# Spreading the Pool engine's scatter of token rows into the expert-sorted buffer over the slots of the attention loop

A Trainium2 kernel in raw Bass, reviewed for correctness before it was run.

## The reference

~~~python
import numpy as np
import jax
import jax.numpy as jnp
def _softmax(x, axis=-1):
    return jax.nn.softmax(x, axis=axis)
def _gelu(x):
    return jax.nn.gelu(x, approximate=True)
def _silu(x):
    return jax.nn.silu(x)
def _sigmoid(x):
    return jax.nn.sigmoid(x)
def _layernorm(x, axis=-1, eps=1e-05):
    m = jnp.mean(x, axis=axis, keepdims=True)
    v = jnp.var(x, axis=axis, keepdims=True)
    return (x - m) / jnp.sqrt(v + eps)
def _scatter_add(tgt, idx, src, axis=0):
    return tgt.at[idx].add(src)
def _segment_sum(src, seg, n):
    return jax.ops.segment_sum(src, seg, n)
kernel_name = 'mk_macaron_d1_jaxref_r8_9aa959'
def setup_inputs(seed: int=0):
    np.random.seed(seed)
    _w = jnp.asarray
    def _L0_attn_setup():
        import jax, jax.numpy as jnp
        import numpy as np
        D_MODEL = 128
        N_HEAD = 16
        N_KV_HEAD = 4
        HEAD_DIM = D_MODEL // N_HEAD
        N_GROUP = N_HEAD // N_KV_HEAD
        ROPE_BASE = 10000.0
        ROPE_DIM = HEAD_DIM
        def _rope_tables(seq_len, dtype):
            half = ROPE_DIM // 2
            inv_freq = 1.0 / ROPE_BASE ** (jnp.arange(0, half, dtype=jnp.float32) * 2.0 / ROPE_DIM)
            pos = jnp.arange(seq_len, dtype=jnp.float32)
            freqs = pos[:, None] * inv_freq[None, :]
            return (jnp.cos(freqs).astype(dtype), jnp.sin(freqs).astype(dtype))
        def _apply_rope(t):
            S = t.shape[2]
            cos, sin = _rope_tables(S, t.dtype)
            half = ROPE_DIM // 2
            t1 = t[..., :half]
            t2 = t[..., half:ROPE_DIM]
            rot = jnp.concatenate([t1 * cos - t2 * sin, t1 * sin + t2 * cos], axis=-1)
            if ROPE_DIM < t.shape[-1]:
                rot = jnp.concatenate([rot, t[..., ROPE_DIM:]], axis=-1)
            return rot
        key = jax.random.key(seed)
        ks = jax.random.split(key, 5)
        B, S = (1, 512)
        sd = 1.0 / np.sqrt(D_MODEL)
        x = jax.random.normal(ks[0], (B, S, D_MODEL), dtype=jnp.float32)
        w_q = jax.random.normal(ks[1], (D_MODEL, N_HEAD * HEAD_DIM), dtype=jnp.float32) * sd
        w_k = jax.random.normal(ks[2], (D_MODEL, N_KV_HEAD * HEAD_DIM), dtype=jnp.float32) * sd
        w_v = jax.random.normal(ks[3], (D_MODEL, N_KV_HEAD * HEAD_DIM), dtype=jnp.float32) * sd
        w_o = jax.random.normal(ks[4], (D_MODEL, D_MODEL), dtype=jnp.float32) * sd
        return {'x': x, 'w_q': w_q, 'w_k': w_k, 'w_v': w_v, 'w_o': w_o}
    _L0_attn_in = _L0_attn_setup()
    def _L0_ffn_setup():
        import jax, jax.numpy as jnp
        import numpy as np
        B, N, D, H, E = (4, 128, 128, 16, 8)
        DK = D // H
        HID = 4 * D
        EPS = 1e-05
        def _layernorm(x, w, b):
            m = jnp.mean(x, axis=-1, keepdims=True)
            v = jnp.mean(jnp.square(x - m), axis=-1, keepdims=True)
            return (x - m) * jax.lax.rsqrt(v + EPS) * w + b
        def _msa(x, w_qkv, w_proj):
            b, n, d = x.shape
            qkv = (x @ w_qkv).reshape(b, n, 3, H, DK)
            q = qkv[:, :, 0].transpose(0, 2, 1, 3)
            k = qkv[:, :, 1].transpose(0, 2, 1, 3)
            v = qkv[:, :, 2].transpose(0, 2, 1, 3)
            attn = jnp.einsum('bhnd,bhmd->bhnm', q, k) * (1.0 / np.sqrt(DK))
            attn = jax.nn.softmax(attn, axis=-1)
            y = jnp.einsum('bhnm,bhmd->bhnd', attn, v)
            y = y.transpose(0, 2, 1, 3).reshape(b, n, d)
            return y @ w_proj
        def _moe_mlp(x, gate_w, gate_b, w1, w2):
            b, n, d = x.shape
            xf = x.reshape(b * n, d)
            logits = xf @ gate_w + gate_b
            one_hot = jax.nn.one_hot(jnp.argmax(logits, axis=-1), E, dtype=xf.dtype)
            h = jax.nn.gelu(jnp.einsum('td,edh->teh', xf, w1), approximate=True)
            y = jnp.einsum('teh,ehd->ted', h, w2)
            out = jnp.einsum('te,ted->td', one_hot, y)
            return out.reshape(b, n, d)
        key = jax.random.key(seed)
        ks = jax.random.split(key, 8)
        s = 0.02
        return {'x': jax.random.normal(ks[0], (B, N, D), jnp.float32), 'ln1_w': jnp.ones((D,), jnp.float32), 'ln1_b': jnp.zeros((D,), jnp.float32), 'w_qkv': jax.random.normal(ks[1], (D, 3 * D), jnp.float32) * s, 'w_proj': jax.random.normal(ks[2], (D, D), jnp.float32) * s, 'ln2_w': jnp.ones((D,), jnp.float32), 'ln2_b': jnp.zeros((D,), jnp.float32), 'gate_w': jax.random.normal(ks[3], (D, E), jnp.float32) * s, 'gate_b': jnp.zeros((E,), jnp.float32), 'w1': jax.random.normal(ks[4], (E, D, HID), jnp.float32) * s, 'w2': jax.random.normal(ks[5], (E, HID, D), jnp.float32) * s}
    _L0_ffn_in = _L0_ffn_setup()
    _d = {'L0_attn_x': _L0_attn_in['x'], 'L0_attn_w_q': _L0_attn_in['w_q'], 'L0_attn_w_k': _L0_attn_in['w_k'], 'L0_attn_w_v': _L0_attn_in['w_v'], 'L0_attn_w_o': _L0_attn_in['w_o'], 'L0_ffn_ln1_w': _L0_ffn_in['ln1_w'], 'L0_ffn_ln1_b': _L0_ffn_in['ln1_b'], 'L0_ffn_w_qkv': _L0_ffn_in['w_qkv'], 'L0_ffn_w_proj': _L0_ffn_in['w_proj'], 'L0_ffn_ln2_w': _L0_ffn_in['ln2_w'], 'L0_ffn_ln2_b': _L0_ffn_in['ln2_b'], 'L0_ffn_gate_w': _L0_ffn_in['gate_w'], 'L0_ffn_gate_b': _L0_ffn_in['gate_b'], 'L0_ffn_w1': _L0_ffn_in['w1'], 'L0_ffn_w2': _L0_ffn_in['w2']}
    _x0 = _d['L0_attn_x']
    _d['L0_attn_x'] = jax.random.normal(jax.random.fold_in(jax.random.key(seed), 1), (8, 512, 128), dtype=_x0.dtype)
    del _x0
    return _d
def reference(L0_attn_x, L0_attn_w_q, L0_attn_w_k, L0_attn_w_v, L0_attn_w_o, L0_ffn_ln1_w, L0_ffn_ln1_b, L0_ffn_w_qkv, L0_ffn_w_proj, L0_ffn_ln2_w, L0_ffn_ln2_b, L0_ffn_gate_w, L0_ffn_gate_b, L0_ffn_w1, L0_ffn_w2):
    def _L0_attn_ref(x, w_q, w_k, w_v, w_o):
        import jax, jax.numpy as jnp
        import numpy as np
        D_MODEL = 128
        N_HEAD = 16
        N_KV_HEAD = 4
        HEAD_DIM = D_MODEL // N_HEAD
        N_GROUP = N_HEAD // N_KV_HEAD
        ROPE_BASE = 10000.0
        ROPE_DIM = HEAD_DIM
        def _rope_tables(seq_len, dtype):
            half = ROPE_DIM // 2
            inv_freq = 1.0 / ROPE_BASE ** (jnp.arange(0, half, dtype=jnp.float32) * 2.0 / ROPE_DIM)
            pos = jnp.arange(seq_len, dtype=jnp.float32)
            freqs = pos[:, None] * inv_freq[None, :]
            return (jnp.cos(freqs).astype(dtype), jnp.sin(freqs).astype(dtype))
        def _apply_rope(t):
            S = t.shape[2]
            cos, sin = _rope_tables(S, t.dtype)
            half = ROPE_DIM // 2
            t1 = t[..., :half]
            t2 = t[..., half:ROPE_DIM]
            rot = jnp.concatenate([t1 * cos - t2 * sin, t1 * sin + t2 * cos], axis=-1)
            if ROPE_DIM < t.shape[-1]:
                rot = jnp.concatenate([rot, t[..., ROPE_DIM:]], axis=-1)
            return rot
        B, S, _ = x.shape
        q = (x @ w_q).reshape(B, S, N_HEAD, HEAD_DIM).transpose(0, 2, 1, 3)
        k = (x @ w_k).reshape(B, S, N_KV_HEAD, HEAD_DIM).transpose(0, 2, 1, 3)
        v = (x @ w_v).reshape(B, S, N_KV_HEAD, HEAD_DIM).transpose(0, 2, 1, 3)
        q = _apply_rope(q)
        k = _apply_rope(k)
        k = jnp.repeat(k, N_GROUP, axis=1)
        v = jnp.repeat(v, N_GROUP, axis=1)
        scale = 1.0 / jnp.sqrt(jnp.asarray(HEAD_DIM, dtype=x.dtype))
        scores = jnp.einsum('bhqd,bhkd->bhqk', q, k) * scale
        attn = jax.nn.softmax(scores, axis=-1)
        out = jnp.einsum('bhqk,bhkd->bhqd', attn, v)
        out = out.transpose(0, 2, 1, 3).reshape(B, S, D_MODEL)
        return out @ w_o
    def _L0_ffn_ref(x, ln1_w, ln1_b, w_qkv, w_proj, ln2_w, ln2_b, gate_w, gate_b, w1, w2):
        import jax, jax.numpy as jnp
        import numpy as np
        B, N, D, H, E = (4, 128, 128, 16, 8)
        DK = D // H
        HID = 4 * D
        EPS = 1e-05
        def _layernorm(x, w, b):
            m = jnp.mean(x, axis=-1, keepdims=True)
            v = jnp.mean(jnp.square(x - m), axis=-1, keepdims=True)
            return (x - m) * jax.lax.rsqrt(v + EPS) * w + b
        def _msa(x, w_qkv, w_proj):
            b, n, d = x.shape
            qkv = (x @ w_qkv).reshape(b, n, 3, H, DK)
            q = qkv[:, :, 0].transpose(0, 2, 1, 3)
            k = qkv[:, :, 1].transpose(0, 2, 1, 3)
            v = qkv[:, :, 2].transpose(0, 2, 1, 3)
            attn = jnp.einsum('bhnd,bhmd->bhnm', q, k) * (1.0 / np.sqrt(DK))
            attn = jax.nn.softmax(attn, axis=-1)
            y = jnp.einsum('bhnm,bhmd->bhnd', attn, v)
            y = y.transpose(0, 2, 1, 3).reshape(b, n, d)
            return y @ w_proj
        def _moe_mlp(x, gate_w, gate_b, w1, w2):
            b, n, d = x.shape
            xf = x.reshape(b * n, d)
            logits = xf @ gate_w + gate_b
            one_hot = jax.nn.one_hot(jnp.argmax(logits, axis=-1), E, dtype=xf.dtype)
            h = jax.nn.gelu(jnp.einsum('td,edh->teh', xf, w1), approximate=True)
            y = jnp.einsum('teh,ehd->ted', h, w2)
            out = jnp.einsum('te,ted->td', one_hot, y)
            return out.reshape(b, n, d)
        x = x + _msa(_layernorm(x, ln1_w, ln1_b), w_qkv, w_proj)
        x = x + _moe_mlp(_layernorm(x, ln2_w, ln2_b), gate_w, gate_b, w1, w2)
        return x
    x = L0_attn_x
    x = x + 0.5 * _L0_ffn_ref(_layernorm(x, axis=-1), L0_ffn_ln1_w, L0_ffn_ln1_b, L0_ffn_w_qkv, L0_ffn_w_proj, L0_ffn_ln2_w, L0_ffn_ln2_b, L0_ffn_gate_w, L0_ffn_gate_b, L0_ffn_w1, L0_ffn_w2)
    x = x + _L0_attn_ref(_layernorm(x, axis=-1), L0_attn_w_q, L0_attn_w_k, L0_attn_w_v, L0_attn_w_o)
    x = x + 0.5 * _L0_ffn_ref(_layernorm(x, axis=-1), L0_ffn_ln1_w, L0_ffn_ln1_b, L0_ffn_w_qkv, L0_ffn_w_proj, L0_ffn_ln2_w, L0_ffn_ln2_b, L0_ffn_gate_w, L0_ffn_gate_b, L0_ffn_w1, L0_ffn_w2)
    return x
_drawn_inputs = setup_inputs
def setup_inputs(seed=0):
    import zlib
    import numpy as np
    out = dict(_drawn_inputs(seed))
    spreads = {'L0_ffn_ln1_w': (1.0, 0.6),
     'L0_ffn_ln1_b': (0.0, 0.8),
     'L0_ffn_ln2_w': (1.0, 0.6),
     'L0_ffn_ln2_b': (0.0, 2.0),
     'L0_ffn_gate_b': (0.0, 0.295)}
    factors = {'L0_ffn_w_qkv': 8.0, 'L0_ffn_w_proj': 8.0}
    for name, (base, spread) in spreads.items():
        noise = np.random.default_rng([zlib.crc32(name.encode()), seed]).standard_normal(out[name].shape)
        drawn = base * np.exp(spread * noise) if base else spread * noise
        out[name] = jnp.asarray(drawn.astype(out[name].dtype))
    for name, factor in factors.items():
        out[name] = (out[name] * factor).astype(out[name].dtype)
    return out
~~~

## The kernel before

This version passed the check below.

Parts that the change does not touch are left out, as marked.

~~~python
from collections import namedtuple
from contextlib import ExitStack
import numpy as np
import concourse.bass as bass
from concourse import mybir
F32 = mybir.dt.float32
F32R = mybir.dt.float32r
U32 = mybir.dt.uint32
ALU = mybir.AluOpType
ACT = mybir.ActivationFunctionType
AX = mybir.AxisListType
P = 128
B, S, D = 8, 512, 128
H, HD = 16, 8
QT = S // P
NT = B * QT
G, J = 4, 4
NG = B * G
KV = 4
E, HID = 8, 512
HT = HID // P
V1 = HD + 1
HALVES = 2
HT_ROWS = NT // HALVES
NBLK = HT_ROWS + E - 1
EPS = 1e-5
SCALE = float(1.0 / np.sqrt(HD))
MROW = 32
PAIRS = J // 2
KSLOT = PAIRS * S
TILE = 64
ROWS = 4 * HD
VCOLS = G * QT * J * V1
VSLOTS = 3
RING = 4
EXPS = 3
HALF = S // 2
AHEAD = 2
SLOTS = 5
EARLY = 2
RINGX = 8
WEIGHTS = 5
LOOK = 4
FIRST = ((-8, 0), (-8, 2), (-7, 0), (-7, 2), (-6, 0), (-6, 2))
SECOND = ((-4, 0), (-4, 2), (-3, 0), (-3, 2), (-2, 0), (-2, 2))
TAIL = ((1, ((0, 0), (0, 2))), (1, ((1, 0),)), (1, ((1, 2),)), (1, ((2, 0),)), (2, ((2, 2),)), (1, ((3, 0),)), (1, ((5, 0),)),
        (2, ((5, 2),)), (0, ((7, 0),)))
EARLY_AT = 4
W = D + 4
REGION = HT_ROWS * P + P
RANKS = QT * E + E
# ... lines 52 to 66 left out
def batches(eng, body):
    for b in range(B):
        body(b)
def cols(tile, start, n):
    return tile[:, bass.ds(start, n)]
class Core:
    pass
def sems(ctx, nc, tag, names):
    handles, fields, values = [], [], []
    for entry in names.split():
        name, _, n = entry.partition(":")
        new = [nc.alloc_semaphore(name=f"{tag}_{name}{i}") for i in range(int(n or 1))]
# ... lines 79 to 85 left out
    return namedtuple("Sems", fields)(*values)
def inverse_root(eng, link, c, value, out, done=None):
    half, odd = c.root[:, 0:QT], c.root[:, QT:2 * QT]
    link(eng.tensor_scalar(half, value, EPS, None, ALU.add))
    link(eng.tensor_tensor(out, half, c.minus_half[:, :], ALU.pow))
    link(eng.tensor_tensor(odd, out, out, ALU.mult))
# ... lines 92 to 109 left out
def setup(nc, c, a):
    with ExitStack() as ctx:
# ... lines 112 to 126 left out
        @block.gpsimd
        def _(pool):
            nc.gpsimd.memset(c.ident[:, :], 0.0)
            nc.gpsimd.memset(c.upper[:, :], 1.0)
# ... lines 131 to 134 left out
            nc.gpsimd.memset(c.empty[:, :, :], 0.0)
            nc.gpsimd.memset(c.rows[:, :, D:W], 0.0).then_inc(s.spread, 1)
            pool.wait_ge(s.spread, 1)
            nc.gpsimd.iota(c.rows[:, :, D].bitcast(U32), pattern=[[P, NT]], base=0, channel_multiplier=1)
            nc.gpsimd.iota(c.empty[:, :, D].bitcast(U32), pattern=[[P, 2 * E]], base=NT * P, channel_multiplier=1)
            nc.gpsimd.affine_select(out=c.ident[:, :], in_=c.ident[:, :], compare_op=ALU.not_equal, fill=1.0,
# ... lines 141 to 168 left out
def later_loads(c, a):
# ... lines 170 to 172 left out
    loads += [
        (c.sorted_x[(E + (E + 1) * half) * REGION:(E + (E + 1) * half) * REGION + E * P, :].rearrange("(u p) w -> p u w", p=P),
         c.empty[:, E:2 * E, :]) for half in range(HALVES)]
    loads += [
# ... lines 177 to 181 left out
def load_outputs(eng, c, b):
    eng.dma_start(c.rows[:, QT * b:QT * (b + 1), 0:D],
                  c.by_token[b * S:(b + 1) * S, :].rearrange("(t p) d -> p t d", p=P)).then_inc(c.x_loaded[b], 16)
Turn = namedtuple("Turn", "first end engine done")
CONSUMER = {"max": "dve", "rows": "dve", "out": "dve", "gate": "dve", "z": "act", "q": "act", "qs": "act", "k": "act",
            "ks": "act", "v": "act", "a": "act", "proj": "act", "n": "act", "rank": "act"}
BETWEEN = (((-4, 0),), ((-4, 2), (-3, 0), (-3, 2)), ((-2, 0),), ((-2, 2),))
class Plan:
    def __init__(self, kinds, ahead):
# ... lines 191 to 209 left out
        for n in range(self.last, self.last + 8):
            self.both(n)
    def ffn(self, b):
        return self.kinds[b]
    def has(self, b):
        return 0 <= b < len(self.kinds)
    def attended(self, n):
        f = len(self.kinds) - 1
        if n == self.last + 1:
            return f
        return (n - 7) // G if n % G == 3 and 0 <= (n - 7) // G < f else None
    def renormed(self, n):
        f = len(self.kinds) - 2
        if n == self.last + 2:
            return f
        g = (n - 9) // G
        return g if n % G == 1 and self.has(g) and g != f and self.ffn(g) else None
    def ranked(self, n):
        f = len(self.kinds) - 2
        if n == self.last + 3:
            return f
        return f + 1 if n == self.last + 7 else None
    def normed_again(self, n):
        f = len(self.kinds) - 1
        if n == self.last + 2:
            return f
        g = (n - 8) // G
        return g if n % G == 0 and 0 <= g < f and self.ffn(g) else None
    def put(self, names):
        for i, name in enumerate(names):
# ... lines 240 to 248 left out
    def slot(self, n, kt):
        names = []
        r = n % G
        if kt == 0 and self.ranked(n) is not None:
            names += [("rank", self.ranked(n))]
        if self.attended(n) is not None:
            names += [("a" if kt == 0 else "proj", self.attended(n))]
        if self.renormed(n) is not None:
            names += [("n" if kt == 0 else "gate", self.renormed(n))]
        if r == 0 and self.has((n + 8) // G):
            names += [("z" if kt == 0 else "q", (n + 8) // G)]
        if r == 1 and self.has((n + 7) // G) and not self.ffn((n + 7) // G):
            names += [("qs" if kt == 0 else "k", (n + 7) // G)]
        if r == 2 and self.has((n + 6) // G):
            b = (n + 6) // G
            names += [("v" if kt else "k" if self.ffn(b) else "ks", b)]
        return names
    def group(self, n, kt):
        names = []
        if kt == 0 and 1 <= n + 1 < self.last:
            names += [("rows", n + 1)]
        if kt == 2 and 1 <= n <= self.last:
            names += [("out", n - 1)]
# ... lines 272 to 278 left out
def stream(nc, c, ctx, a, label, kinds, past, blocks):
    plan = Plan(kinds, label > 0)
    turns, last = plan.turns, plan.last
    nb = len(kinds)
    first_ffn = kinds.index(True)
    gathers = label > 0
    if True:
        s = sems(ctx, nc, f"s{label}", "filled freed evacuated first max_hi split recip max_rows:5 q_loaded:5 k_loaded:5 "
                 "scores probs pv out_copied links dve_links first_stored:2 var_ready std_ready normed renormed stats:2 moments:2 added combined roped hi lo:2 "
                 "stored:2 choices onehot chosen located scattered:2 tabled table tails:2")
        ring, scp = c.bank[0:RING], c.bank[RING:RING + EXPS]
        outp = c.bank[7]
# ... lines 291 to 303 left out
        def outputs(f):
            return c.rows[:, f % B * QT:(f % B + 1) * QT, 0:D]
        def tokens(tile, b):
            return cols(tile, b % B * S, S)
        def parts(j):
            r = TILE * (j % 2)
# ... lines 310 to 330 left out
        def straight(eng, i, part):
            dst, done = ((c.Q, s.q_loaded[0]), (c.K, s.k_loaded[0]))[i]
            for tile in range(2):
                for copy in range(2):
                    r = TILE * tile + HD * (2 * part + copy if i == 0 else 2 * copy + part)
                    eng.dma_start(dst[r:r + HD, 0:KSLOT].bitcast(F32).rearrange("d (a n) -> d a n", a=PAIRS),
                                  (hi, lo)[part](0)[i][2 * HD * tile:2 * HD * (tile + 1), :]).then_inc(done, 16)
                    yield
        def combine_batch(eng, link, done, b):
            n, y, x = outputs(b), by_token(tokens(c.Y, b)), by_token(tokens(c.X, b))
            link(eng.tensor_tensor(n, n, y, ALU.add))
            link(eng.tensor_scalar(n, n, 0.5, None, ALU.mult))
            done(eng.tensor_tensor(x, x, n, ALU.add))
        def norm_batch(eng, link, b, root):
# ... lines 345 to 348 left out
            link(eng.tensor_tensor(n, x, each(mean), ALU.subtract))
            if plan.ffn(b):
                link(eng.tensor_tensor(y, n, each(r), ALU.mult))
                link(eng.tensor_tensor(both, r, r, ALU.mult))
# ... lines 353 to 363 left out
        def sum_experts(eng, link, out, x, temp):
# ... lines 365 to 367 left out
            link(eng.tensor_tensor(out, two[:, :, 0], two[:, :, 1], ALU.add))
        def half_of(f):
            return (f - first_ffn) // (B // HALVES)
        def tile_of(f):
            return QT * ((f - first_ffn) % (B // HALVES))
        def ends_half(f):
            return tile_of(f) + QT == HT_ROWS
        def ranks_at(i):
            return cols(c.rank, i % 2 * RANKS, RANKS)
        def count(eng, link, f):
            i = f - first_ffn
            eng.wait_ge(s.onehot, i + 1)
            wait(eng, s.chosen, i)
            onehot = cols(c.onehot, i % 2 * QT * E, QT * E)
            for t in range(QT):
                ins = eng.tensor_tensor(prior(c, half_of(f), tile_of(f) + t + 1), prior(c, half_of(f), tile_of(f) + t), onehot[:, t * E:(t + 1) * E], ALU.add)
                if t < QT - 1:
                    link(ins)
            ins.then_inc(s.chosen, 1)
            eng.wait_ge(s.chosen, i + 1)
        def locate(eng, link, f, temp):
            i = f - first_ffn
            released(eng, *(("gate", f + 1) if f < nb - 2 else ("rank", f)))
            place, total = temp[:, 40:40 + QT * E], temp[:, 72:72 + QT]
            onehot = cols(c.onehot, i % 2 * QT * E, QT * E)
            link(eng.tensor_tensor(te(place), te(ranks_at(i)[:, 0:QT * E]), outer(cols(c.first, half_of(f) * E, E), QT), ALU.add))
            link(eng.tensor_tensor(place, place, onehot, ALU.mult))
            sum_experts(eng, link, total, place, temp)
            eng.tensor_copy(c.pos[:, QT * i:QT * (i + 1)], total).then_inc(s.located, 1)
        def rotate_batch(eng, link, i, b):
            x = full(b)[i]
# ... lines 399 to 401 left out
        def whole_ready(eng, i, b):
            if plan.ffn(b):
                released(eng, "k" if i else "q", b)
            else:
                eng.wait_ge(s.hi, 2 * b + i + 1)
        def write_tails(eng, half, experts):
            eng.wait_ge(s.tabled, half + 1)
            for expert in experts:
                at = half * E + expert
                row = eng.value_load(c.tail_at[0:1, at:at + 1], min_val=0, max_val=HALVES * (E + 1) * REGION - P)
                eng.dma_start(c.sorted_x[bass.ds(row, P), :], c.empty[:, expert, :]).then_inc(s.tails[half], 16)
                yield
        def sync(sp):
            def clear_rows(g):
                sp.wait_ge(c.zeroed, 16)
                for tile in range(2):
                    r = TILE * tile + ROWS
                    sp.dma_start(c.Q[r:r + 2 * HD, g * KSLOT:(g + 1) * KSLOT].bitcast(F32), c.zero_rows).then_inc(s.q_loaded[g], 16)
            def load(n):
# ... lines 421 to 425 left out
                if n >= SLOTS or label:
                    clear_rows(g)
                for tile in range(2):
                    sp.dma_start(c.Q[TILE * tile:TILE * tile + ROWS, g * KSLOT:(g + 1) * KSLOT].bitcast(F32),
                                 c.q_scratch[n % NG, tile, :, :]).then_inc(s.q_loaded[g], 16)
                if n == 1 or n % G == 0:
                    stored(sp, 1, n // G + 1)
                for tile in range(2):
                    for copy in range(2):
                        r = TILE * tile + 2 * HD * copy
                        sp.dma_start(c.K[r:r + 2 * HD, g * KSLOT:(g + 1) * KSLOT].bitcast(F32),
                                     c.k_scratch[n % NG, tile, :, :]).then_inc(s.k_loaded[g], 16)
            def rows_of_max(n):
                g = n % SLOTS
                if n:
                    released(sp, "rows", n)
                else:
                    sp.wait_ge(s.first, 2)
                for tile in range(2):
                    r = TILE * tile + ROWS
                    sp.dma_start(c.Q[r:r + 2, g * KSLOT:(g + 1) * KSLOT].bitcast(F32).rearrange("i (a n) -> i a n", n=P),
                                 c.maxT[16 * tile:16 * tile + 16, n % 2 * P:(n % 2 + 1) * P].bitcast(F32))\
                        .then_inc(s.max_rows[g], 16)
            def opening():
# ... lines 450 to 480 left out
                        late_loads(sp, c, a)
                    if n == 0 and label == 1:
                        blocks.all_stored(sp, HALVES * NBLK)
                        for b in range(B // HALVES, B):
                            load_outputs(sp, c, b)
                    if n >= 1 and later:
                        dst, src = later.pop(0)
                        sp.dma_start(dst, src).then_inc(c.rest, 16)
                for g in range(SLOTS):
                    sp.wait_ge(s.max_rows[g], 32 * len(range(g, last, SLOTS)))
                if label == 0:
                    sp.wait_ge(c.rest, 16 * len(later_loads(c, a)))
            def routed(half):
                sp.wait_ge(s.tails[half], 16 * E)
                sp.wait_ge(s.scattered[half], 16 * HT_ROWS)
                sp.wait_ge(s.table, half + 1)
            def tail():
                for _ in write_tails(sp, 0, range(E)):
                    pass
                routed(0)
                yield from pause(NBLK)
                yield from write_tails(sp, 1, range(0, E, 2))
                routed(1)
            return opening, main, tail
        def gpsimd(pool):
            link = chain(pool, s.links)
            r = c.rstd[:, 0:QT]
            def combine_outputs(b):
                pool.wait_ge(c.x_loaded[b], 32)
                combine_batch(nc.gpsimd, link, lambda ins: ins.then_inc(s.combined, 1), b)
            def norm(b):
                pool.wait_ge(s.moments[0], b + 1)
                pool.wait_ge(s.normed, b)
                filled(pool, "z", b - 1)
                norm_batch(nc.gpsimd, link, b, lambda value, out: inverse_root(nc.gpsimd, link, c, value, out))
                pool.wait_ge(s.normed, b + 1)
            def norm_again(f):
                i = f - first_ffn
                pool.wait_ge(s.moments[1], i + 1)
                mean, var = c.moments[:, 1, :, 0], c.moments[:, 1, :, 1]
                y, n = by_token(tokens(c.Y, f)), outputs(f)
                inverse_root(pool, link, c, var, r)
                link(nc.gpsimd.tensor_tensor(n, y, each(mean), ALU.subtract))
                nc.gpsimd.tensor_tensor(n, n, each(r), ALU.mult).then_inc(s.renormed, 1)
                pool.wait_ge(s.renormed, i + 1)
            def scatter(f):
                i = f - first_ffn
                pool.wait_ge(s.located, i + 1)
                for t in range(QT * i, QT * (i + 1)):
                    nc.gpsimd.indirect_dma_start(
                        c.sorted_x[:, :], bass.IndirectOffsetOnAxis(ap=c.pos[:, t:t + 1], axis=0),
                        c.rows[:, t, :], None).then_inc(s.scattered[half_of(f)], 16)
            def scatter_slowly(f):
                i = f - first_ffn
                pool.wait_ge(s.located, i + 1)
                for t in range(QT * i, QT * (i + 1)):
                    nc.gpsimd.indirect_dma_start(
                        c.sorted_x[:, :], bass.IndirectOffsetOnAxis(ap=c.pos[:, t:t + 1], axis=0),
                        c.rows[:, t, :], None).then_inc(s.scattered[half_of(f)], 16)
                    yield
            def rotate(i, b):
                released(pool, "ks" if i else "qs", b)
                rotate_batch(nc.gpsimd, link, i, b)
            def low_part(i, b):
                whole_ready(pool, i, b)
                if not apart(b):
                    stored(pool, i, b)
                nc.gpsimd.tensor_tensor(lo(b)[i].bitcast(F32R), full(b)[i], hi(b)[i], ALU.subtract).then_inc(s.lo[i], 1)
                pool.wait_ge(s.lo[i], b + 1)
                for _ in store(pool, i, b, s.stored[i], (0, 1)):
                    pass
            def add(f):
                released(pool, "proj", f)
                res = tokens(c.Y if plan.ffn(f) else c.X, f)
                nc.gpsimd.tensor_tensor(res, res, c.added[:, :], ALU.add).then_inc(s.added, 1)
                pool.wait_ge(s.added, f + 1)
            def root_early(b):
                pool.wait_ge(s.moments[0], b + 1)
                wait(pool, s.normed, b)
                inverse_root(pool, link, c, c.moments[:, 0, :, 1], r, lambda ins: ins.then_inc(s.std_ready, 1))
                pool.wait_ge(s.std_ready, b + 1)
            def opening():
                if label == 0:
                    nc.gpsimd.memset(c.K[:, :].bitcast(F32), -1.0).then_inc(c.k_clear, 1)
                    nc.gpsimd.memset(c.V[:, :], 1.0).then_inc(c.v_clear, 1)
                else:
                    yield from pause(EARLY_AT + 2)
                    root_early(0)
                    yield from pause(4)
                    root_early(1)
                    yield
                    combine_outputs(EARLY)
                    yield from pause(5)
                    rotate(0, 1)
                    yield
                    low_part(0, 1)
                    rotate(1, 1)
                    yield from pause(2)
                    low_part(1, 1)
            def main():
                for n in range(-4, last):
                    k = n % G
                    if plan.normed_again(n) is not None:
                        norm_again(plan.normed_again(n))
                    if n == -3:
                        norm(EARLY)
                    if label and n < 0:
                        continue
                    if k == 1:
                        b = (n + 7) // G
                        if b and plan.has(b) and plan.ffn(b):
                            low_part(0, b)
                        elif b and plan.has(b):
                            rotate(0, b)
                        if gathers and EARLY < (n + 11) // G < B:
                            combine_outputs((n + 11) // G)
                        f = (n - 13) // G
                        if 0 <= f < nb - 3 and plan.ffn(f):
                            locate(nc.gpsimd, link, f, c.temp[0])
                            scatter(f)
                    if k == 2:
                        b = (n + 6) // G
                        if b and plan.has(b) and plan.ffn(b):
                            low_part(1, b)
                        elif b and plan.has(b):
                            low_part(0, b)
                            rotate(1, b)
                    if k == 3:
                        b = (n + 5) // G
                        if b and plan.has(b) and not plan.ffn(b):
                            low_part(1, b)
                        if (n + 9) // G > EARLY and plan.has((n + 9) // G):
                            norm((n + 9) // G)
                        f = (n - 11) // G
                        if 0 <= f < nb - 2 and plan.ffn(f):
                            count(nc.gpsimd, link, f)
                    if plan.attended(n) is not None:
                        add(plan.attended(n))
            def tail():
                for length, slots in TAIL:
                    for d, kt in slots:
                        if (d, kt) == (0, 2):
                            norm_again(nb - 2)
                        if (d, kt) == (1, 2):
                            add(nb - 1)
                        if (d, kt) == (2, 0):
                            norm_again(nb - 1)
                    if slots[0][0] < 2:
                        yield from pause(length)
                yield
                for f in range(nb - 3, nb):
                    yield from scatter_slowly(f)
            return opening, main, tail
        def tensor(pe):
            def bank_for(*name):
                t = turns[name]
                for u in range(t.first, t.end):
                    if u >= RING:
                        engine, done = plan.release[u - RING]
                        pe.wait_ge(s.freed if engine == "dve" else s.evacuated, done)
                return ring[t.first % RING]
            def fill(ins, *name):
                t = turns[name]
                ins.then_inc(s.filled, t.end - t.first)
            def max_score(n, qt, j):
                bank = bank_for("max", n, qt, j)
                fill(nc.tensor.matmul(bank, q4[parts(j), n % SLOTS, j // 2, qt * P:(qt + 1) * P],
                                      k4[parts(j), n % SLOTS, j // 2, :], start=True, stop=True), "max", n, qt, j)
            def turn_max(n):
                pe.wait_ge(s.split, n + 1)
                bank = bank_for("rows", n) if n else outp
                ins = nc.tensor.transpose(bank[0:32, 0:P], c.split[:, 32 * (n % 2):32 * (n % 2) + 32].bitcast(F32), c.ident[:, :])
                if n:
                    fill(ins, "rows", n)
                else:
                    ins.then_inc(s.first, 1)
            def score(n, kt, j):
                x = (n * QT + kt) * J + (j ^ 1)
                wait(pe, s.probs, x - EXPS + 1)
                nc.tensor.matmul(scp[x % EXPS][:, :], k4[parts(j), n % SLOTS, j // 2, kt * P:(kt + 1) * P],
                                 q4[parts(j), n % SLOTS, j // 2, :], start=True, stop=True).then_inc(s.scores, 1)
            def weigh(n, kt, half):
                if half == 0:
                    pe.wait_ge(s.probs, (n * QT + kt + 1) * J)
# ... lines 665 to 686 left out
            def project(kind, b):
                if kind in ("q", "k"):
                    w = c.wqk if plan.ffn(b) else c.wqk_mid
                else:
                    w = c.wqk_rot
# ... lines 692 to 695 left out
            def project_v(b):
                wv, nv = (c.wv_ffn, D) if plan.ffn(b) else (c.wv, KV * HD)
                bank = bank_for("v", b)
                released(pe, "z", b)
# ... lines 700 to 710 left out
            def project_out(f):
                bank = bank_for("proj", f)
                released(pe, "a", f)
                if label == 0 and f == 0:
                    pe.wait_ge(c.late, 16 * c.late_loads)
                weight = c.wproj if plan.ffn(f) else c.wo
                for t in range(QT):
                    ins = nc.tensor.matmul(bank[:, t * P:(t + 1) * P], c.turned[:, t * P:(t + 1) * P], weight[:, :],
                                           start=True, stop=True)
                fill(ins, "proj", f)
            def turn_renormed(f):
                bank = bank_for("n", f)
                pe.wait_ge(s.renormed, f - first_ffn + 1)
                n = outputs(f)
                for t in range(QT):
                    ins = nc.tensor.transpose(bank[:, t * P:(t + 1) * P], n[:, t, :], c.ident[:, :])
                fill(ins, "n", f)
            def gate(f):
                bank = bank_for("gate", f)
                released(pe, "n", f)
                for t in range(QT):
                    ins = nc.tensor.matmul(bank[:, t * E:(t + 1) * E], c.turned[:, t * P:(t + 1) * P], c.gate_w[:, :],
                                           start=True, stop=True)
                if first_ffn < f < nb - 1:
                    ins = ranks(bank[:, QT * E:QT * E + RANKS], f - 1)
                fill(ins, "gate", f)
            def ranks(out, f):
                i = f - first_ffn
                pe.wait_ge(s.chosen, i + 1)
                n = QT * E
                nc.tensor.matmul(out[:, 0:n], c.upper[:, :], cols(c.onehot, i % 2 * n, n), start=True, stop=False)
                ins = nc.tensor.matmul(out[:, 0:n], c.ones[:, :], cols(c.before, ((HT_ROWS + 1) * half_of(f) + tile_of(f)) * E, n),
                                       start=False, stop=True)
                if ends_half(f):
                    ins = nc.tensor.matmul(out[:, n:n + E], c.ones[:, :], prior(c, half_of(f), HT_ROWS), start=True, stop=True)
                return ins
            def rank(f):
                fill(ranks(bank_for("rank", f), f), "rank", f)
            def group(n, kt):
                for kind, i in plan.groups.get((n, kt), ()):
                    if kind == "rows":
                        turn_max(i)
                    elif kind == "rank":
# ... lines 754 to 829 left out
        def scalar(act):
# ... lines 831 to 838 left out
            def copy_z(b, bank):
                if b:
                    filled(act, "v", b - 1)
                if plan.ffn(b):
                    ins = nc.scalar.activation(c.zT[:, :], bank, ACT.Identity, bias=c.ln[:, 1:2], scale=c.ln[:, 0:1])
                else:
                    ins = nc.scalar.activation(c.zT[:, :], bank, ACT.Copy)
                evacuated(ins, "z", b)
            def copy_qk(kind, b, bank):
# ... lines 848 to 854 left out
                ins = nc.scalar.activation(full(b)[i], bank, ACT.Copy)
                if plan.ffn(b):
                    ins = nc.scalar.activation(hi(b)[i].bitcast(F32R), bank, ACT.Copy)
                evacuated(ins, kind, b)
# ... lines 859 to 861 left out
            def copy_v(b, bank):
                if label == 0 and b == 0:
                    act.wait_ge(c.v_clear, 1)
                v = cols(c.V, b % VSLOTS * VCOLS, VCOLS)
                if plan.ffn(b):
                    ins = nc.scalar.activation(v.rearrange("p (h e) -> p h e", e=V1)[:, :, 0:HD],
                                               bank.rearrange("p (h d) -> p h d", d=HD), ACT.Copy)
# ... lines 869 to 874 left out
            def copy_attended(f, bank):
                if f == nb - 1:
                    filled(act, "gate", f - 2)
                elif f:
                    filled(act, "gate" if plan.ffn(f - 1) else "proj", f - 1)
                evacuated(nc.scalar.activation(c.turned[:, :], bank, ACT.Copy), "a", f)
            def copy_added(f, bank):
                wait(act, s.added, f)
                evacuated(nc.scalar.activation(c.added[:, :], bank, ACT.Copy), "proj", f)
            def copy_rank(f, bank):
                i = f - first_ffn
                wait(act, s.located, i - 1)
                n = RANKS if ends_half(f) else QT * E
                evacuated(nc.scalar.activation(ranks_at(i)[:, 0:n], bank[:, 0:n], ACT.Copy), "rank", f)
            def copy_renormed(f, bank):
                if f == nb - 2:
                    filled(act, "proj", nb - 1)
                elif f == nb - 1:
                    filled(act, "gate", nb - 2)
                evacuated(nc.scalar.activation(c.turned[:, :], bank, ACT.Identity, bias=c.ln[:, 3:4],
                                               scale=c.ln[:, 2:3]), "n", f)
            def group(n, kt):
                if kt == 0 and n % G == 2 and plan.has((n + 6) // G) and not plan.ffn((n + 6) // G):
                    high_part(0, (n + 6) // G)
                if kt == 0 and n % G == 3 and plan.has((n + 5) // G) and not plan.ffn((n + 5) // G):
                    high_part(1, (n + 5) // G)
                for kind, i in plan.groups.get((n, kt), ()):
# ... lines 902 to 919 left out
            def roots(b):
                for i in range(1 + plan.ffn(b)):
                    act.wait_ge(s.var_ready, sum(1 + plan.ffn(x) for x in range(b)) + i + 1)
                    nc.scalar.activation(c.root[:, QT:2 * QT], c.root[:, 0:QT], ACT.Sqrt).then_inc(s.std_ready, 1)
            def send_first():
# ... lines 925 to 981 left out
        def vector(dve):
# ... lines 983 to 1002 left out
            def copy_rows(n):
                if n >= 2:
                    dve.wait_ge(s.max_rows[(n - 2) % SLOTS], 32 * ((n - 2) // SLOTS + 1))
                if n:
                    bank = ring[turns["rows", n].first % RING]
                    filled(dve, "rows", n)
                else:
                    bank = outp
                    dve.wait_ge(s.first, 1)
                ins = nc.vector.tensor_copy(cols(c.maxT, n % 2 * P, P), bank[0:32, 0:P])
                if n:
                    freed(ins, "rows", n)
                else:
                    ins.then_inc(s.first, 1)
# ... lines 1017 to 1026 left out
            def add_gate_bias(f):
                if label == 0 and f == 0:
                    dve.wait_ge(c.late, 16 * c.late_loads)
                filled(dve, "gate", f)
                i = f - first_ffn
                bank = ring[turns["gate", f].first % RING]
                ins = nc.vector.tensor_tensor(
# ... lines 1034 to 1036 left out
                    ALU.add)
                if 0 < i and f < nb - 1:
                    wait(dve, s.located, i - 2)
                    n = RANKS if ends_half(f - 1) else QT * E
                    ins = nc.vector.tensor_copy(ranks_at(i - 1)[:, 0:n], bank[:, QT * E:QT * E + n])
                freed(ins, "gate", f)
            def group(n, kt):
                for kind, i in plan.groups.get((n, kt), ()):
                    if kind == "rows":
                        copy_rows(i)
                    elif kind == "out":
                        normalise(i)
                    elif kind == "gate":
                        add_gate_bias(i)
                        if i >= nb - 2:
                            for step in range(5):
                                choose(i, step)
                            count(nc.vector, link, i)
                        if i == nb - 2:
                            locate(nc.vector, link, nb - 3, c.temp[1])
                    elif kind == "rank" and i >= nb - 2:
                        locate(nc.vector, link, i, c.temp[1])
                        if i == nb - 1:
                            table(1)
            def statistics(which, src, tiles):
# ... lines 1062 to 1084 left out
            def before_norm_again(f, kt):
                y, i = tokens(c.Y, f), f - first_ffn
                if kt == 0:
                    dve.wait_ge(s.added, f + 1)
# ... lines 1089 to 1093 left out
            def choose(f, step):
                i = f - first_ffn
                wait(dve, s.choices, 4 * i + step)
                lg, onehot = cols(c.logits, i % 2 * QT * E, QT * E), cols(c.onehot, i % 2 * QT * E, QT * E)
# ... lines 1098 to 1108 left out
                else:
                    wait(dve, s.located, i - 1)
                    nc.vector.tensor_tensor(te(onehot), te(mask), inner(best, E), ALU.is_equal).then_inc(s.onehot, 1)
            def choices(n, kt):
# ... lines 1113 to 1156 left out
            def root_first(value, out):
                roots[0] += 1
                if label:
                    dve.wait_ge(s.std_ready, roots[0])
                    return
                nc.vector.tensor_scalar(c.root[:, 0:QT], value, EPS, None, ALU.add).then_inc(s.var_ready, 1)
                dve.wait_ge(s.std_ready, roots[0])
                link(nc.vector.reciprocal(out, c.root[:, QT:2 * QT]))
# ... lines 1165 to 1234 left out
def experts(nc, c, ctx):
# ... lines 1236 to 1265 left out
    def sync(sp):
        def block(i):
            wait(sp, s.stored[i % ring], 16 * (i // ring))
            row = sp.value_load(at_block(c.row_at, i), min_val=0, max_val=HALVES * (E + 1) * REGION - P)
            sp.dma_start(x_sb(i), c.sorted_x[bass.ds(row, P), :]).then_inc(s.loaded[i % ring], 16)
        return block
    def gpsimd(pool):
        def block(i):
            pool.wait_ge(s.out_copied, i + 1)
            nc.gpsimd.indirect_dma_start(
                c.by_token[:, :], bass.IndirectOffsetOnAxis(ap=x_sb(i)[:, D:D + 1].bitcast(U32), axis=0),
                y_sb[i % ring], None).then_inc(s.stored[i % ring], 16)
        return block
    def tensor(pe):
# ... lines 1280 to 1389 left out
def build(nc, a, out):
    with ExitStack() as ctx:
        def sb(name, shape, dt=F32):
            return ctx.enter_context(nc.sbuf_tensor(name, shape, dt))
        c = Core()
        c.nc = nc
        c.late, c.weights = ctx.enter_context(nc.semaphore("late")), ctx.enter_context(nc.semaphore("weights"))
        c.x_loaded = [ctx.enter_context(nc.semaphore(f"x_loaded{b}")) for b in range(B)]
        c.late_loads = 3
        c.q_clear, c.k_clear, c.v_clear = (ctx.enter_context(nc.semaphore(n)) for n in ("q_clear", "k_clear", "v_clear"))
        c.rest, c.zeroed = ctx.enter_context(nc.semaphore("rest")), ctx.enter_context(nc.semaphore("zeroed"))
# ... lines 1401 to 1430 left out
        c.banks = banks = ctx.enter_context(nc.psum_tensor("banks", [P, 8 * 512], F32))
        c.bank = [banks[:, i * 512:(i + 1) * 512] for i in range(8)]
        c.q_scratch = nc.dram_tensor("q_scratch", [NG, 2, ROWS, KSLOT], F32).ap()
        c.k_scratch = nc.dram_tensor("k_scratch", [NG, 2, 2 * HD, KSLOT], F32).ap()
        c.zero_rows = nc.dram_tensor("zero_rows", [2 * HD, KSLOT], F32).ap()
        c.sorted_x = nc.dram_tensor("sorted_x", [HALVES * (E + 1) * REGION, W], F32).ap()
        c.by_token = nc.dram_tensor("by_token", [NT * P + 2 * E * P, D], F32).ap()
        setup(nc, c, a)
        with ExitStack() as parts:
# ... lines 1440 to 1456 left out
            with whole as engines:
# ... lines 1458 to 1460 left out
                @engines.gpsimd
                def _(pool):
                    program("gpsimd", pool)
                @engines.tensor
# ... lines 1465 to 1472 left out
def rope_tables():
# ... lines 1474 to 1477 left out
    return (np.tile(np.concatenate([cos, cos]), (H, 1)), np.tile(np.concatenate([-sin, sin]), (H, 1)))
def by_tile(heads):
    return np.asarray(heads).reshape(G, PAIRS, 2, HD, -1).transpose(0, 2, 3, 1, 4).reshape(P, -1)
def kernel(**inputs):
# ... lines 1482 to 1505 left out
    for k, v in data.items():
        arrays[f"in_{k}"] = v
        args[k] = nc.dram_tensor(f"in_{k}", v.shape, mybir.dt.from_np(v.dtype), kind="ExternalInput").ap()
    out = nc.dram_tensor("out_x", (B, S, D), F32, kind="ExternalOutput").ap()
# ... lines 1510 to 1513 left out
~~~

## The change

Each FFN batch sends four 128-token tiles to `c.sorted_x` with indirect DMAs from the Pool queue. Until now all four were issued back to back, straight after `locate`, in one slot of the main loop. The new version makes `scatter(f, tile)` issue one tile and calls it once per slot, so that descriptor generation is spread over four slots and other Pool work is not held up behind a burst. `scatter_slowly` in the tail reuses the same helper, one tile per yield.

~~~diff
--- before.py
+++ after.py
@@ -522,22 +522,18 @@
                 inverse_root(pool, link, c, var, r)
                 link(nc.gpsimd.tensor_tensor(n, y, each(mean), ALU.subtract))
                 nc.gpsimd.tensor_tensor(n, n, each(r), ALU.mult).then_inc(s.renormed, 1)
                 pool.wait_ge(s.renormed, i + 1)
-            def scatter(f):
+            def scatter(f, tile):
                 i = f - first_ffn
+                t = QT * i + tile
                 pool.wait_ge(s.located, i + 1)
-                for t in range(QT * i, QT * (i + 1)):
-                    nc.gpsimd.indirect_dma_start(
-                        c.sorted_x[:, :], bass.IndirectOffsetOnAxis(ap=c.pos[:, t:t + 1], axis=0),
-                        c.rows[:, t, :], None).then_inc(s.scattered[half_of(f)], 16)
+                nc.gpsimd.indirect_dma_start(
+                    c.sorted_x[:, :], bass.IndirectOffsetOnAxis(ap=c.pos[:, t:t + 1], axis=0),
+                    c.rows[:, t, :], None).then_inc(s.scattered[half_of(f)], 16)
             def scatter_slowly(f):
-                i = f - first_ffn
-                pool.wait_ge(s.located, i + 1)
-                for t in range(QT * i, QT * (i + 1)):
-                    nc.gpsimd.indirect_dma_start(
-                        c.sorted_x[:, :], bass.IndirectOffsetOnAxis(ap=c.pos[:, t:t + 1], axis=0),
-                        c.rows[:, t, :], None).then_inc(s.scattered[half_of(f)], 16)
+                for tile in range(QT):
+                    scatter(f, tile)
                     yield
             def rotate(i, b):
                 released(pool, "ks" if i else "qs", b)
                 rotate_batch(nc.gpsimd, link, i, b)
@@ -596,9 +592,8 @@
                             combine_outputs((n + 11) // G)
                         f = (n - 13) // G
                         if 0 <= f < nb - 3 and plan.ffn(f):
                             locate(nc.gpsimd, link, f, c.temp[0])
-                            scatter(f)
                     if k == 2:
                         b = (n + 6) // G
                         if b and plan.has(b) and plan.ffn(b):
                             low_part(1, b)
@@ -615,8 +610,11 @@
                         if 0 <= f < nb - 2 and plan.ffn(f):
                             count(nc.gpsimd, link, f)
                     if plan.attended(n) is not None:
                         add(plan.attended(n))
+                    f = (n - 13) // G
+                    if 0 <= f < nb - 3 and plan.ffn(f):
+                        scatter(f, (n - 13) % G)
             def tail():
                 for length, slots in TAIL:
                     for d, kt in slots:
                         if (d, kt) == (0, 2):
~~~

## The check

The check is the build for the chip, then a run in the instruction-level simulator with its race detector on. The run must end, and the outputs must be finite and agree with the reference within bounds. The ways it can end:

A. it passes
B. a data race: two accesses to the same memory (SBUF, PSUM or DRAM) that nothing orders, a PSUM bank conflict among them
C. a semaphore race: a wait that different increments can meet, or an increment or clear that is not ordered with a wait and can change what the wait sees
D. deadlock or hang: instructions wait on each other for ever, whether the build finds the cycle, the simulator stops, or the run times out
E. NaN or inf turns up in an output or on the way
F. wrong values: finite, but they differ from the reference by more than the check allows
G. a read of memory that was never written or still holds another tile's data, or an access out of bounds
H. the build refuses the kernel: no space, an operand or instruction that the hardware rules do not allow, or a check of the builder such as low-precision accumulation
I. the chip stops the program with an error

## The review, before the run

**Schedule before.** At `k == 1`, `f = (n - 13) // G`, so batch f was located and fully scattered at n = 4f + 13. The guard `f < nb - 3` leaves the last three batches to `for f in range(nb - 3, nb): yield from scatter_slowly(f)`.

**Schedule after.** Tile t of batch f is issued at n = 4f + 13 + t, since the code calls `scatter(f, (n - 13) % G)`. `locate` still runs at 4f + 13, earlier in the same trip, so tile 0 follows it. Tile 3 is issued at 4f + 16, one trip before the next `locate`.

**End of the loop (least trusted place).** The loop is `for n in range(-4, last)`. The definition of `last` is in omitted lines, but the visible code fixes it at 4·nb:
- The rule `(n - 8) // G` puts the second norm of batch nb-2 at n = 4nb. The tail does it at `(d, kt) == (0, 2)`, which is n = last.
- Groups run over 0..last-1, four for each batch.

The largest n in `main` is therefore 4nb - 1. For the last batch of the main loop, f = nb - 4:
- tile 0 at 4nb - 3 is issued;
- tile 1 at 4nb - 2 is issued;
- tile 2 at 4nb - 1 is issued, as (4nb - 14) % 4 = 2;
- tile 3 at 4nb = last is never reached.

The tail begins at nb - 3, so it does not issue that tile either. In stream 0, with nb = 8, the lost tile is tile 3 of f = 4, which is t = 19. If stream 1 has 16 batches, it loses tile 3 of f = 12.

**Counts against waits.** `half_of(4) = (4 - 0) // 4 = 1`.
- Half 0 (f = 0..3) gets 16 scatters, which is 256, and its last tile goes out at n = 28. `routed(0)` passes.
- Half 1 gets 3 from f = 4 and 4 each from f = 5, 6, 7. That is 15 scatters, or 240.

`routed(1)` runs `sp.wait_ge(s.scattered[half], 16 * HT_ROWS)` with HT_ROWS = 16, so it waits for 256. No other visible code increments `s.scattered[1]`. SP stops there for ever.

SP also issues the expert block loads from `c.sorted_x`, so the half-1 blocks are never loaded. The Pool's `pool.wait_ge(s.out_copied, i + 1)` and the engines behind those loads then starve too. The wait also stops the missing rows from being read, so the hang comes before any wrong value or unwritten read.

**Checked and found safe.**
- `c.pos`: `locate` writes columns `QT * i : QT * (i + 1)`, and each scatter waits `s.located` ≥ i + 1. The next batch writes other columns.
- `c.rows`: batch f's rows are final after `norm_again` at 4f + 8. Label 1 reloads them only after `blocks.all_stored`. Delaying a read by up to three slots meets no visible writer.
- `s.located` waits: the repeated waits are already satisfied and use `wait_ge`, so a later increment cannot spoil them.
- `c.sorted_x`: `pos` and the tail rows address different rows of an expert's region, and SP waits for both before it loads.
- Early trips: a non-negative f needs n ≥ 13, so label 1's `continue` for n < 0 skips no scatter. `plan.ffn(f)` excludes the attention batches.
- `add` now precedes the scatter within a trip, and neither depends on the other.
- `scatter_slowly` has the same four issues and four yields as before; only its `located` wait is repeated.
- Operand shapes, dtypes and numerics are unchanged.

A repair would issue tile 3 of batch nb - 4 at the start of the tail, or run that batch's scatter whole.

Chances: A 3%, B 1%, C 1%, D 92%, E 0%, F 1%, G 1%, H 1%, I 0%.

Forecast: D

## The result

The version deadlocked.

~~~text
DeadlockException: Deadlock detected!
simulate(): machine quiescent with 5 timeline(s) still parked — deadlock:
  core 0 I-10543: parked on SemWait { wait: SyncWait { sync_type: semaphore, id: 122, ant_name: Some("e_loaded7"), wait_mode: sem_ge_imm, wait_value: Some(48), wait_reg: None }, receive_overhead_ns: 12 }
  core 0 I-1104: parked on SemWait { wait: SyncWait { sync_type: semaphore, id: 189, ant_name: Some("s0_scattered1"), wait_mode: sem_ge_imm, wait_value: Some(256), wait_reg: None }, receive_overhead_ns: 0 }
  core 0 I-23481: parked on SemWait { wait: SyncWait { sync_type: semaphore, id: 123, ant_name: Some("e_turned0"), wait_mode: sem_ge_imm, wait_value: Some(24), wait_reg: None }, receive_overhead_ns: 4 }
  core 0 I-32956: parked on SemWait { wait: SyncWait { sync_type: semaphore, id: 126, ant_name: Some("e_hidden0"), wait_mode: sem_ge_imm, wait_value: Some(23), wait_reg: None }, receive_overhead_ns: 11 }
  core 0 I-4054: parked on SemWait { wait: SyncWait { sync_type: semaphore, id: 129, ant_name: Some("e_out_copied0"), wait_mode: sem_ge_imm, wait_value: Some(22), wait_reg: None }, receive_overhead_ns: 8 }
  Core 0: SP is stuck at I-1104 (EventSemaphore, just before kernel.py:1267): s0_scattered1 (Sem189) is 240 and must be >= 256. Everything found on this core that adds to it has run; PL I-4027 (DMACopy, kernel.py:530) is the last in program order.
  Core 0: ACT is stuck at I-23481 (EventSemaphore, just before kernel.py:1315): e_turned0 (Sem123) is 23 and must be >= 24. PE I-10544 (Matmult, kernel.py:1281) would add 1, but comes 1 instruction after I-10543, where PE is stuck; 68 more instructions would add to it.
  Core 0: PL is stuck at I-4054 (RegisterMove, just before kernel.py:1273): e_out_copied0 (Sem129) is 21 and must be >= 22. ACT I-23488 (Activation, kernel.py:1323) would add 1, but comes 5 instructions after I-23481, where ACT is stuck; 70 more instructions would add to it.
  Core 0: DVE is stuck at I-32956 (FusedRegOps, just before kernel.py:1340): e_hidden0 (Sem126) is 22 and must be >= 23. PE I-10551 (Matmult, kernel.py:1287) would add 1, but comes 6 instructions after I-10543, where PE is stuck; 69 more instructions would add to it.
  Core 0: PE is stuck at I-10543 (EventSemaphore, just before kernel.py:1281): e_loaded7 (Sem122) is 32 and must be >= 48. SP I-1118 (DMACopy, kernel.py:1268) would add 16, but comes 5 instructions after I-1104, where SP is stuck; 8 more instructions would add to it.
~~~

## The repair

A later version passed the same check. Against the failing version:

~~~diff
--- before.py
+++ after.py
@@ -595,31 +595,34 @@
                             locate(nc.gpsimd, link, f, c.temp[0])
                     if k == 2:
                         b = (n + 6) // G
                         if b and plan.has(b) and plan.ffn(b):
                             low_part(1, b)
                         elif b and plan.has(b):
                             low_part(0, b)
                             rotate(1, b)
                     if k == 3:
+                        f = (n - 13) // G
+                        if 0 <= f < nb - 3 and plan.ffn(f):
+                            scatter(f, 2)
                         b = (n + 5) // G
                         if b and plan.has(b) and not plan.ffn(b):
                             low_part(1, b)
                         if (n + 9) // G > EARLY and plan.has((n + 9) // G):
                             norm((n + 9) // G)
                         f = (n - 11) // G
                         if 0 <= f < nb - 2 and plan.ffn(f):
                             count(nc.gpsimd, link, f)
                     if plan.attended(n) is not None:
                         add(plan.attended(n))
                     f = (n - 13) // G
-                    if 0 <= f < nb - 3 and plan.ffn(f):
-                        scatter(f, (n - 13) % G)
+                    if k and 0 <= f < nb - 3 and plan.ffn(f):
+                        scatter(f, (0, 0, 1, 3)[k])
             def tail():
                 for length, slots in TAIL:
                     for d, kt in slots:
                         if (d, kt) == (0, 2):
                             norm_again(nb - 2)
                         if (d, kt) == (1, 2):
                             add(nb - 1)
                         if (d, kt) == (2, 0):
                             norm_again(nb - 1)
~~~

## Which parts matter

Each of these was run through the same check:

- only the part of the repair at lines 604 to 604 (from `b = (n + 5) // G`) of the failing version: failed with a data race ("RaceCondition: Single-core race (core 0) / WRITE(sorted_x) without proper synchronization with prior op WRITE(sorted_x) that updates s0_scattered0 to 48, but this WRITE only waited on s0_scattered0 >= 0. Both are SDMA packets (numbered per (queue, engine) ring, over the whole run, in the order their producers registered them): prior is packet #32 on SWDGE queue 0 (qPoolDynamic) engine 0; current is packet #33 on SWDGE queue 0 (qPoolDynamic) engine 0: same ring (engine 0), but no packet from #32 up to (not including) #33 carries DMB or WB, and a bit on th")
- only the part of the repair at lines 615 to 616 (from `if 0 <= f < nb - 3 and plan.ffn(f):`) of the failing version: deadlocked, as before

## Why

**The fault.** The changed code gives batch f one scatter per trip: `scatter(f, (n - 13) % G)` with `f = (n - 13) // G`. Tile t of batch f therefore goes out in trip n = 4f + 13 + t, and tile 3 needs trip 4f + 16. The old code sent all four tiles in trip 4f + 13.

The Pool loop is `for n in range(-4, last)`. The definition of `last` is in an omitted line. The second norm of batch nb-2 falls at n = 4nb by `(n - 8) // G`, and the tail performs it at `(d, kt) == (0, 2)`, which is n = `last`. So `last` is 4nb.

The guard `f < nb - 3` admits f = nb-4 as the last batch of this loop. Its tile 3 would need n = 4(nb-4) + 16 = 4nb = `last`, a trip that does not exist. The tail covers only `for f in range(nb - 3, nb)`. One indirect DMA is never issued.

**The count.** In stream 0, with eight batches, the lost scatter is tile 3 of f = 4, in half 1. Batch 4 gives 3 increments of 16, and batches 5, 6 and 7 give 4 each: 15 × 16 = 240. `routed(1)` waits for `16 * HT_ROWS` = 256. The tool reports `s0_scattered1 (Sem189) is 240 and must be >= 256`.

**Who waits for whom.** SP reaches `routed(1)` before its block loads of half 1. The Pool is already past its scatters that add to `s0_scattered1`. The last of them, `PL I-4027 (DMACopy, kernel.py:530)`, precedes I-4054, where it stands in an expert block. So nothing later can raise the semaphore: `Everything found on this core that adds to it has run`. This is an absent increment, not a cycle.

The other engines starve behind SP:
- PE waits for `e_loaded7` to reach 48, which a later SP load would add.
- ACT waits for `e_turned0`, and DVE for `e_hidden0`; matmuls after PE's stop would add to both.
- The Pool waits for `e_out_copied0`, which ACT would add.

The values fit half 0 having been loaded. NBLK is 16 + 8 - 1 = 23, and ACT waits for `e_turned0` to go from 23 to 24, which fits block 23, the first of half 1.

**The repair.** It packs the four tiles into the trips with k = 1, 2 and 3:
- `scatter(f, (0, 0, 1, 3)[k])` issues tiles 0, 1 and 3 at the ends of those trips.
- The inserted `scatter(f, 2)` issues tile 2 near the start of the k = 3 trip.
- `if k` removes the k = 0 trip.

The last scatter of batch f is then in trip 4f + 15, at most 4nb - 1, which the loop reaches. The missing data is really sent, so this is a cure. The diff contains nothing unrelated.

**The parts.** Neither part suffices.
- With the insertion alone, tile 2 is sent twice in trip 4f + 15, once by the new call and once by `(n - 13) % G`. For f = 0 the first sending raises `s0_scattered0` to 48 as the third scatter. The second writes the same rows with only `s0_scattered0 >= 0` waited for, which is the reported race.
- With the changed end of the trip alone, tile 2 of every main-loop batch is missing. By arithmetic half 0 gets 4 × 3 × 16 = 192 against 256, so `routed(0)` should already stop. The run says only that it deadlocked; its message is not shown.

**Not settled.** Stream 1 should lose one tile by the same formula, but the run stopped in stream 0 first. Issuing tile 3 of batch nb-4 at the start of the tail would also complete the count; not run.

## On a chip

It would hang on a chip too: SP waits for a semaphore value that no instruction will ever supply. This rests on the code and on the Trainium skill's page "Debugging Trainium Hangs", which names unsatisfiable semaphore waits among the kernel-level causes of a hang.

## The review in hindsight

The review forecast D and named the exact mechanism. The deciding step was to turn `(n - 13) % G` into a trip number for each tile and hold the largest one against the end of `range(-4, last)`: "tile 3 at 4nb = last is never reached". The definition of `last` is not printed, so the review derived it from the second norm of batch nb-2, placed both by `(n - 8) // G` and by the tail's `(d, kt) == (0, 2)`.

It then checked the other half of the hand-over, that "the tail begins at nb - 3", and carried the loss through to the count: 15 scatters, 240 against 256. The tool printed the same two numbers and the same wait. Its account of the starving engines behind SP also agrees with the report.

No flaw in the review changes the result. Its proposed repair differs from the one that passed and was not run.

## What to carry to other kernels

When a burst of work in one loop trip is spread over several trips, compute the trip of the last piece for the last item that the guard admits, and compare it with the loop's end and with where the epilogue takes over. Then count increments against the waiter's total for each semaphore: one lost DMA was enough to leave 240 against 256 and stop five engines. When work is redistributed, check that each piece is issued exactly once, because half of this repair sent one tile twice and raced, and the other half left one out and deadlocked.
